# Sign-based causal attention followed by a normalised, capacity-limited expert feed-forward layer

A Trainium2 kernel in raw Bass, and a series of changes to it. Each change is traced through the code, then its result is given.

For each of four batches the kernel runs 40 attention steps `(g, j)`: TensorE forms scores from sign-valued queries and keys in PSUM banks 0 to 3, ScalarE and VectorE turn them into a high and a low part of the weights in `hl_ring`, and TensorE sums the weighted values in banks 4 and 5. VectorE adds the residual and takes row statistics, GpSimd computes the reciprocal deviations, ScalarE normalises, and each token is routed to one of 32 experts and scattered into a DRAM buffer with a capacity of 320 rows per expert. The second phase loads each expert's rows and weights and runs gate, up and down products, with a second normalisation before the results are written out. Every engine has its own instruction stream, and tables such as `SUM`, `STATS` and `KEY` give the step at which side work is issued. Only explicit semaphore waits order the engines and the DMA queues.

## The inputs

The reference program's inputs, by name, type and shape:

~~~text
L0_attn_x: float32 [4, 2048, 256]
L0_attn_bv_q: float32 [256]
L0_attn_bv_k: float32 [256]
L0_attn_bv_v: float32 [256]
L0_ffn_w_router: float32 [256, 32]
L0_ffn_w_gate: float32 [32, 256, 256]
L0_ffn_w_up: float32 [32, 256, 256]
L0_ffn_w_down: float32 [32, 256, 256]
~~~

## The kernel

This version passes the check below. Parts that the changes do not touch are left out, as marked.

~~~python
from contextlib import ExitStack
import numpy as np
import concourse.bass as bass
from concourse import mybir
ALU = mybir.AluOpType
ACT = mybir.ActivationFunctionType
AX_X = mybir.AxisListType.X
F32 = mybir.dt.float32
F32R = mybir.dt.float32r
BF16 = mybir.dt.bfloat16
U32 = mybir.dt.uint32
P = 128
EPS = 1e-5
MASKED = -30000.0
SKIP = 65536.0
NOBODY = 1 << 20
GT = 4
GQ = GT * P
WRING = 5
SB = 4
PV = SB
SUM = {0: (4, 4), 1: (13, 13), 2: (23, 24), 3: (40, 41)}
ROWS = {0: 5, 1: 13, 2: 24, 3: 41}
STATS = {3: 1, 0: 6, 1: 17, 2: 25}
NORM = {3: (6, 6, 7, 7), 0: (10, 11, 11, 11), 1: (21, 22, 23, 23), 2: (30, 31, 31, 32)}
TURN = {3: 5, 0: 11, 1: 20, 2: 29}
COPY = {3: 9, 0: 14, 1: 23, 2: 33}
ROUTE = {3: 6, 0: 12, 1: 24, 2: 30}
LCOPY = {3: 9, 0: 16, 1: 28, 2: 34}
LTURN = {3: 6, 0: 13, 1: 26, 2: 31}
PICK = {3: 9, 0: 16, 1: 29, 2: 33}
COUNT = {3: 8, 0: 17, 1: 28, 2: 34}
EXPS = {3: 14, 0: 18, 1: 31, 2: 35}
PLACE = {3: 11, 0: 20, 1: 30, 2: 38}
GATE = {3: (14, 15), 0: (18, 19), 1: (30, 30), 2: (37, 39)}
AHEAD = (0, 1)
SIGN = {2: 0, 3: 17, 0: 25, 1: 37}
PREP = {2: 6, 3: 17, 0: 35, 1: 36}
QUERY = {2: 7, 3: 20, 0: 26, 1: 39}
KEY = {1: (1, 3), 2: (8, 10), 3: (26, 27), 0: (31, 33)}
VHIGH = {2: 13, 3: 26, 0: 34, 1: 39}
def kernel_body(nc, x, bv_q, bv_k, bv_v, w_router, w_gate, w_up, w_down, out):
    B, T, D = x.shape
    E, _, F = w_gate.shape
    NT = B * T // P
    NG = T // GQ
    DC, FC = D // P, F // P
    N_TOK = B * T
    CAP = -(-5 * N_TOK // (4 * E))
    ROW = D + 2
    CT = -(-CAP // P)
    CFULL = CAP // P
    CREST = CAP - CFULL * P
    SLOTS = E * CAP
    ZR = 2
    assert NG == 4 and DC == 2 and FC == 2 and NT == 64 and CREST > 0 and E == 32
    STEPS = [(g, j) for g in range(NG) for j in range(GT * g + GT)]
    OFF = [0, 4, 12, 24]
    NS = len(STEPS)
    END = [OFF[g] + GT * g + GT for g in range(NG)]
    U = 4
    assert (E - 4) % U == 0
    out_rows = out.rearrange("b t d -> (b t) d")
    buf = nc.dram_tensor("expert_rows", [SLOTS, ROW], F32)
    buf_rows = buf.ap()
    with ExitStack() as ctx:
        def sb(name, shape, dt):
            return ctx.enter_context(nc.sbuf_tensor(name, shape, dt))
        def sem(name):
            return ctx.enter_context(nc.semaphore(name))
        ps = ctx.enter_context(nc.psum_tensor("ps", [P, 8, 512], F32))
# ... lines 72 to 111 left out
        UR = 2 * U
        raw = xall[:, 0:6 * UR, :].rearrange("p (s k) f -> p s k f", k=6)
        WK = 5
        w_h, w_l = (v_hl[:, n, 0:WK * 3, :].rearrange("p (s k) f -> p s k f", s=3) for n in range(2))
        r_flat = hl_ring[:, :, :, :].rearrange("p a r t -> p (a r t)")
        XN = DC * 2 * CAP
        x_h, x_l = (r_flat[:, n * 2 * XN:(n + 1) * 2 * XN].rearrange("p (s k t) -> p s k t", s=2, t=2 * CAP)
                    for n in range(2))
        HN = FC * CAP
# ... lines 121 to 126 left out
        RO = CT * ROW
        res_odd = xs[:, :, :, :].rearrange("p s t w -> p (s t w)")[:, RO:RO + GT * D]\
            .rearrange("p (i d) -> p i d", d=D)
        res = (res_even, res_odd)
        z = sb("z", [P, 3, CT, D], F32)
        o_third = sb("o_third", [P, CT, D], F32)
        v_f32 = z[:, :, :, :].rearrange("p a t d -> p (a t) d")[:, 0:GT, :]
        zst = sb("zst", [P, CT, 6], F32)
        zmv = sb("zmv", [P, 3, CT, 2], F32)
        zrs = sb("zrs", [P, 3, 4, CT], F32)
        zq = sb("zq", [P, 5, CT], F32)
        NIDS = 2 * U
        ids = sb("ids", [P, NIDS, CT], U32)
        o_s = (alone[:, 0, 0:CT, :], alone[:, 1, 0:CT, :], o_third[:, :, :])
        x_in = [sem(f"x_in{q}") for q in range(NG)]
        bvec_in = sem("bvec_in")
        bv_row_in = sem("bv_row_in")
        w_r_in = sem("w_r_in")
        zero_step = sem("zero_step")
        zero_out = sem("zero_out")
        consts = sem("consts")
        consts_step = sem("consts_step")
        table_ready = sem("table_ready")
        bsgn_ready = sem("bsgn_ready")
        bv_row_ready = sem("bv_row_ready")
        qksgn_ready = sem("qksgn_ready")
        sgn_ready = sem("sgn_ready")
        vs_ready = sem("vs_ready")
        vs_first = sem("vs_first")
        vh_first = sem("vh_first")
        v_first = sem("v_first")
        vh_ready = sem("vh_ready")
# ... lines 159 to 225 left out
        def atleast(eng, s, value, settle=False):
            if isinstance(value, int) and value <= 0:
                return
            if settle and not isinstance(value, int):
                value = eng.to_reg(value)
                eng.wait_ge(consts, 11)
            eng.wait_ge(s, value)
        block = ctx.enter_context(nc.Block(no_gpsimd_drain=True))
        M0, M1 = 6, 7
        RN = 8
        logits = ps[:, M0, 0:GT * E].rearrange("p (i e) -> p i e", e=E)
        own_pos, over = (ps[:, M0, (GT + n) * E:(GT + n) * E + GT] for n in range(2))
        def x1_by_act(G, tiles):
            return G * GT + (min(tiles, GT // 2) if isinstance(G, int) and G == B * NG - 1 else tiles)
        def tiles_of(e):
            return range(CFULL + e % 2)
        def tiles_to(e):
            return (2 * CFULL + 1) * (e // 2) + CFULL * (e % 2)
        def stored(e):
            return 16 * sum(len(tiles_of(o)) for o in range(e % 3, e + 1, 3))
        def turned_cols(e):
            return (e % 2) * CAP, (e % 2) * CAP + CAP
        def sums(e, t):
            if e == E - 1 and t == 1:
                return ps[:, 0, 0:D]
            return ps[:, 6 + t // 2, (t % 2) * D:(t % 2 + 1) * D]
        def rest_cols(e):
            return (0, CREST) if e % 2 else (CFULL * P, CAP)
        def own_cols(e):
            return (CREST, CAP) if e % 2 else (0, CFULL * P)
        def cols(k):
            g, j = STEPS[k]
            return g, j, max(0, j - GT * g) * P
        @block.sync
        def _(sp):
            def load_x(b, q):
                src = x[b, q * GQ:(q + 1) * GQ, :].rearrange("(i p) d -> p i d", p=P)
                sp.dma_start(xall[:, bass.ds(b * (T // P) + GT * q, GT), :], src).then_inc(x_in[q], 16)
            load_x(0, 0)
            sp.dma_start(bv_row[:, :], bv_v.partition_broadcast(P)).then_inc(bv_row_in, 16)
            for n, v in enumerate((bv_q, bv_k)):
                sp.dma_start(bvec[:, n, :], v.rearrange("(c p) -> p c", p=P),
                             allow_slow_non_contiguous=True).then_inc(bvec_in, 16)
            load_x(0, 1)
            sp.dma_start(w_r[:, :, :], w_router.rearrange("(c p) e -> p c e", p=P)).then_inc(w_r_in, 16)
# ... lines 271 to 276 left out
            def store_alone(G, par):
                atleast(sp, alone_ready, G + 1)
                dst = out_rows[bass.ds(G * GQ, GQ), :].rearrange("(i p) d -> p i d", p=P)
                sp.dma_start(dst, alone[:, par, :, :]).then_inc(alone_out[par], 16)
            def turn_signs(b, q):
                sp.wait_ge(sgn_ready, b * NG + q + 1)
                sp.wait_ge(scores_ready, (b - 1) * NS + min(NS, OFF[3] + GT * q + GT))
                sp.dma_start(q_t[:, q, :, :].rearrange("p c (i t) -> p (c i) t", t=P),
                             sgn[:, :, :, :].rearrange("p c i d -> p (c i d)"), transpose=True).then_inc(qt_in, 16)
            def next_x(b, q):
                sp.wait_ge(v_ready, (b - 1) * NG + q + 1)
                sp.wait_ge(sgn_ready, (b - 1) * NG + q + 1)
                load_x(b, q)
            for b in range(1, B):
                G = (b - 1) * NG
# ... lines 292 to 305 left out
            def load_raw(e):
                for n, w in enumerate((w_gate, w_up, w_down)):
                    sp.dma_start(raw[:, e % UR, 2 * n:2 * n + 2, :],
                                 w[e].rearrange("(c p) f -> p c f", p=P)).then_inc(raw_in[e % UR], 16)
# ... lines 310 to 315 left out
            def load_xs(e):
                rows = buf_rows[e * CAP:e * CAP + CFULL * P, :]
                sp.dma_start(xs[:, e % U, 0:CFULL, :], rows.rearrange("(i p) w -> p i w", p=P))\
                    .then_inc(xs_in[e % U], 16)
            def load_ids(e):
# ... lines 321 to 324 left out
                if e % 2:
                    for h in range(2):
                        rows = buf_rows[(e - 1 + h) * CAP + CFULL * P:(e + h) * CAP, D + 1:D + 2].bitcast(U32)
                        sp.dma_start(ids[h * CREST:(h + 1) * CREST, o, CFULL:CT], rows,
                                     allow_slow_non_contiguous=True).then_inc(ids_in[o], 16)
            def load_rest(m):
                for h in range(2):
                    e = 2 * m + h
                    sp.dma_start(xs[h * CREST:(h + 1) * CREST, m % U, CFULL, :],
                                 buf_rows[e * CAP + CFULL * P:(e + 1) * CAP, :]).then_inc(rest_in[m % U], 16)
            last = (B - 1) * NG
            for e in range(U, UR):
# ... lines 337 to 342 left out
            load_xs(0)
            sp.dma_start(xs[CREST:2 * CREST, 0, CFULL, :], buf_rows[CAP + CFULL * P:2 * CAP, :]).then_inc(rest_in[0], 16)
            load_xs(1)
            store_alone(last + NG - 1, (NG - 1) % 2)
# ... lines 347 to 370 left out
        def _(pool):
# ... lines 372 to 376 left out
            g_.memset(ident[:, :], 0.0).then_inc(consts_step, 1)
            g_.memset(identb[:, :], 0.0).then_inc(consts_step, 1)
            g_.memset(tri[:, :], 1.0).then_inc(consts_step, 1)
            g_.memset(maskb[:, :], 0.0).then_inc(consts_step, 1)
            g_.memset(onesb[:, :], 1.0).then_inc(consts, 1)
            g_.memset(mhalf[:, :], -0.5).then_inc(consts, 1)
# ... lines 383 to 397 left out
            def values_signed(b, q):
                atleast(pool, x_in[q], (b + 1) * 16, settle=True)
                atleast(pool, v_ready, b * NG + q, settle=True)
                g_.tensor_tensor(v_f32, xall[:, bass.ds(b * (T // P) + GT * q, GT), :],
                                 bv_row[:, :].unsqueeze(1).broadcast_to([P, GT, D]), ALU.mult).then_inc(vs_ready, 1)
            def values_low(b, q):
                sl = slice(GT * q, GT * q + GT)
                atleast(pool, vh_ready, b * NG + q + 1, settle=True)
                g_.tensor_tensor(v_hl[:, 1, sl, :], v_f32, v_hl[:, 0, sl, :].bitcast(F32), ALU.subtract)\
                    .then_inc(v_ready, 1)
            def rstd(G, par):
# ... lines 409 to 412 left out
                var = mv[:, :, 1]
                g_.tensor_scalar(small[:, 0, :], var, EPS, None, ALU.add).then_inc(rstd_step, 1)
                g_.tensor_tensor(small[:, 6, :], mv[:, :, 0], mone[:, :], ALU.mult).then_inc(rstd_step, 1)
                atleast(pool, rstd_step, base + 2, settle=True)
# ... lines 417 to 422 left out
                atleast(pool, rstd_step, base + 6, settle=True)
                g_.tensor_scalar(small[:, 4, :], small[:, 3, :], EPS / 4, None, ALU.add).then_inc(rstd_step, 1)
                atleast(pool, rstd_step, base + 7, settle=True)
                g_.tensor_tensor(small[:, 5, :], small[:, 4, :], mhalf[:, :], ALU.pow).then_inc(rstd_step, 1)
# ... lines 427 to 433 left out
            def token_numbers(G, par):
                g_.tensor_copy(xrow[:, par, :, D + 1].bitcast(U32), tok[:, :]).then_inc(tok_step, 1)
                atleast(pool, tok_step, G * 2 + 1, settle=True)
                g_.tensor_scalar(tok[:, :], tok[:, :], float(GQ), None, ALU.add).then_inc(tok_step, 1)
                atleast(pool, tok_step, G * 2 + 2, settle=True)
            def scatter(G, par):
                atleast(pool, gate_ready, G + 1, settle=True)
                atleast(pool, slot_ready, G + 1, settle=True)
                for i in range(GT):
                    g_.indirect_dma_start(
                        out=buf_rows, out_offset=bass.IndirectOffsetOnAxis(ap=slot[:, par, i:i + 1], axis=0),
                        in_=xrow[:, par, i, :], in_offset=None, bounds_check=SLOTS - 1,
                        oob_is_err=False).then_inc(scattered[par], 16)
            def batch(b, first, last):
                n = b * NG
                if not first:
                    rstd(n - 1, 1)
                    values_low(b, 1)
                    rows_alone(n - 1, 2 * b - 1, 1)
                    token_numbers(n - 1, 1)
                rstd(n, 0)
                values_signed(b, 2)
                values_low(b, 2)
                rows_alone(n, 2 * b, 0)
                token_numbers(n, 0)
                if not first:
                    scatter(n - 1, 1)
                rstd(n + 1, 1)
                values_signed(b, 3)
                if first:
                    pool.wait_ge(zero_out, 16 * (SLOTS // (P * ZR)))
                rows_alone(n + 1, 2 * b, 1)
                token_numbers(n + 1, 1)
                scatter(n, 0)
                rstd(n + 2, 0)
                values_low(b, 3)
                if not last:
                    values_signed(b + 1, 0)
                rows_alone(n + 2, 2 * b + 1, 0)
                token_numbers(n + 2, 0)
                scatter(n + 1, 1)
                if not last:
                    values_low(b + 1, 0)
                    pool.wait_ge(gate_step, 3 * (n + 2) + 2)
                    values_signed(b + 1, 1)
                if not last:
                    scatter(n + 2, 0)
            pool.wait_ge(consts, 11)
            pool.wait_ge(bv_row_ready, 1)
            pool.wait_ge(x_in[0], 16)
            g_.tensor_tensor(v_f32[:, 0:1, :], xall[:, 0:1, :], bv_row[:, :].unsqueeze(1), ALU.mult)\
                .then_inc(vs_first, 1)
            pool.wait_ge(key_first, 1)
            g_.tensor_tensor(v_f32[:, 1:GT, :], xall[:, 1:GT, :],
                             bv_row[:, :].unsqueeze(1).broadcast_to([P, GT - 1, D]), ALU.mult).then_inc(vs_ready, 1)
            pool.wait_ge(v_first, 1)
            pool.wait_ge(v_ready, 1)
            values_signed(0, 1)
            values_low(0, 1)
            batch(0, True, False)
            for b in range(1, B - 1):
                batch(b, False, False)
            batch(B - 1, False, True)
            last = (B - 1) * NG
            def second_rstd(R, n):
                e, p = R * U + n, n % 2
                ct, q = CFULL + p, e % 3
                pool.wait_ge(zmv_ready, tiles_to(e + 1))
                g_.tensor_scalar(zrs[:, q, 0, 0:ct], zmv[:, q, 0:ct, 1], EPS / 4, None, ALU.add).then_inc(zr_step, 1)
                g_.tensor_tensor(zrs[:, q, 3, 0:ct], zmv[:, q, 0:ct, 0], mone[:, 0:ct], ALU.mult).then_inc(zr_step, 1)
                pool.wait_ge(zr_step, 3 * e + 2)
# ... lines 505 to 542 left out
            for R in range((E - 4) // U):
                for n in range(3, 3 + U):
                    turn(R, n)
            RL = (E - 4) // U
            turn(RL, 3)
            store(RL, 1, range(1))
            second_rstd(RL, 2)
            store(RL, 1, tiles_of(1)[1:])
            store(RL, 2, tiles_of(2))
            store(RL, 3, tiles_of(3))
            for o in range(E - 3, E):
                pool.wait_ge(os_out[o % 3], stored(o))
        @block.scalar
        def _(act):
            s_ = nc.scalar
            act.wait_ge(consts, 11)
            s_.activation(spare[:, :], spare[:, :], ACT.Sigmoid).then_inc(table_ready, 1)
            def signs(b, q):
                act.wait_ge(x_in[q], (b + 1) * 16)
                if b > 0:
                    atleast(act, qt_in, 16 * ((b - 1) * NG + q))
                atleast(act, sgn_turned, min(b * NG + q, NG))
                s_.activation(sgn[:, :, :, :].rearrange("p c i d -> p i c d"),
                              xall[:, bass.ds(b * (T // P) + GT * q, GT), :].rearrange("p i (c d) -> p i c d", d=P),
                              ACT.Sign)\
                    .then_inc(sgn_ready, 1)
            def values_high(b, q):
                act.wait_ge(vs_ready, b * NG + q + 1)
                atleast(act, pv_done, (b - 1) * NS + OFF[3] + GT * q + GT)
                s_.activation(v_hl[:, 0, GT * q:GT * q + GT, :], v_f32, ACT.Copy).then_inc(vh_ready, 1)
            def weights(b, k):
                g, j, lo = cols(k)
# ... lines 575 to 581 left out
            def normalise(G, turn, par, tiles=range(GT)):
                act.wait_ge(rstd_step, G * RN + 4)
                atleast(act, scattered[par], turn * 16 * GT)
                for i in tiles:
                    s_.activation(xrow[:, par, i, 0:D], res[par][:, i, :], ACT.Identity,
                                  bias=small[:, 7, i:i + 1], scale=small[:, 1, i:i + 1]).then_inc(x1_ready, 1)
            def copy_x1t(G, chunks=range(DC)):
                act.wait_ge(x1_turned, G + 1)
                atleast(act, lgt_done, G)
                for c in chunks:
                    s_.activation(x1_t[:, c, :], ps[:, M0 + c, :], ACT.Copy).then_inc(x1t_ready, 1)
            def copy_lgt(G):
                act.wait_ge(lgt_done, G + 1)
                atleast(act, logits_done, G)
                s_.activation(lg_t[:, :], ps[:, M0, 0:P], ACT.Copy).then_inc(lgt_ready, 1)
            def gates(G):
                act.wait_ge(below_ready, G + 1)
                atleast(act, gate_ready, G)
                s_.activation(sg[:, 0, :, :], below[:, :, :], ACT.Sigmoid).then_inc(sg_ready, 1)
                s_.activation(sg[:, 1, :, :], below[:, :, :], ACT.Sigmoid, scale=-1.0).then_inc(sg_ready, 1)
            def high_weights(R, n):
                e, s, p = R * U + n, (R * U + n) % UR, n % 2
                act.wait_ge(raw_in[s], 48 * (e // UR + 1))
                atleast(act, y_done, tiles_to(e - 2) if e > 2 else 0)
                atleast(act, wl_ready, e - 2)
                s_.activation(w_h[:, e % 3, :, :], raw[:, s, 0:WK, :], ACT.Copy).then_inc(wh_ready, 1)
            def batch(b, first, last):
                for k in range(NS):
                    weights(b, k)
                    for g in (3, 0, 1, 2):
                        if g == 3 and first:
                            continue
                        bb = b - 1 if g == 3 else b
                        turn = 2 * b + {3: -1, 0: 0, 1: 0, 2: 1}[g]
                        for i in range(GT):
                            if k == NORM[g][i]:
                                normalise(bb * NG + g, turn, g % 2, range(i, i + 1))
                        if k == COPY[g]:
                            copy_x1t(bb * NG + g)
                        if k == LCOPY[g]:
                            copy_lgt(bb * NG + g)
                        if k == EXPS[g]:
                            gates(bb * NG + g)
                    if first and k == 0:
                        signs(0, 1)
                    if first and k == 5:
                        values_high(0, 1)
                    for q in range(NG):
                        if q in AHEAD and last:
                            continue
                        bb = b + 1 if q in AHEAD else b
                        if k == (max(SIGN[q], 4) if first else SIGN[q]):
                            signs(bb, q)
                        if k == VHIGH[q]:
                            values_high(bb, q)
                    if last and k in (NS - 4, NS - 2):
                        act.wait_ge(pv_done, (B - 1) * NS + OFF[3] + 2 * WK)
                        high_weights(0, (k - NS + 4) // 2)
            signs(0, 0)
            act.wait_ge(bvec_in, 32)
            s_.activation(bsgn[:, :, :], bvec[:, :, :], ACT.Sign).then_inc(bsgn_ready, 1)
            act.wait_ge(bv_row_in, 16)
            s_.activation(bv_row[:, :], bv_row[:, :], ACT.Sign).then_inc(bv_row_ready, 1)
            act.wait_ge(qksgn_ready, 1)
            act.wait_ge(qt_ready, 1)
            s_.activation(k_t[:, 0, 0:GQ], q_t[:, 0, 0, :], ACT.Copy, scale=qk_sgn[:, 0:1]).then_inc(kt_ready, 1)
            act.wait_ge(vs_first, 1)
            s_.activation(v_hl[:, 0, 0:1, :], v_f32[:, 0:1, :], ACT.Copy).then_inc(vh_first, 1)
            batch(0, True, False)
            for b in range(1, B - 1):
# ... lines 652 to 663 left out
            for par in range(2):
                act.wait_ge(scattered[par], 16 * GT * B * NG // 2)
            act.dma_start(xs[0:CREST, 0, CFULL, :], buf_rows[CFULL * P:CAP, :]).then_inc(rest_in[0], 16)
            def high_x(R, n):
                e, p = R * U + n, n % 2
# ... lines 669 to 678 left out
            def silu(R, n, f):
                e = R * U + n
                act.wait_ge(gu_done, FC * e + f + 1)
                atleast(act, hp_ready if f == 0 else h_ready, e)
                s_.activation(act_s[:, f, :], ps[:, 2 + 2 * f, 0:CAP], ACT.Silu).then_inc(silu_ready, 1)
            def high_hidden(R, n):
# ... lines 685 to 687 left out
                atleast(act, y_done, tiles_to(e - 1) if e > 1 else 0)
                s_.activation(act_q[:, e % U, :], ps[:, 3, slice(*rest_cols(e))], ACT.Copy).then_inc(hr_ready, 1)
                s_.activation(act_r[:, p, 0, :], ps[:, 3, lo:hi], ACT.Copy).then_inc(hh_ready, 1)
            def second_norm(R, n):
                e, p = R * U + n, n % 2
# ... lines 693 to 718 left out
            RL = (E - 4) // U
# ... lines 720 to 728 left out
        def _(pe):
            mm = nc.tensor.matmul
            def keep_warm(n, bank=0, moving=q_t[:, 0, 0, :]):
                for _ in range(n):
                    mm(ps[:, bank, 0:moving.shape[-1]], onesb[:, :], moving, start=True, stop=True)
            def scores(b, k):
                g, j, lo = cols(k)
                n = b * NS + k
                if j == 0:
                    if b == 0:
                        pe.wait_ge(qt_ready, g + 1)
                    else:
                        pe.wait_ge(qt_in, 16 * ((b - 1) * NG + g + 1))
                if j == GT * g:
                    if n == 0:
                        pe.wait_ge(key_first, 1)
                    pe.wait_ge(kt_ready, DC * (b * NG + g + 1) - 1)
                atleast(pe, al_ready, n - SB + 1)
                o = ps[:, k % SB, lo:GQ]
                diag = j >= GT * g
                if diag:
                    mm(ps[:, k % SB, lo:lo + P], identb[:, :], maskb[:, :], start=True, stop=False,
                       skip_group_check=True)
                for c in range(DC):
                    last = mm(o, k_t[:, c, j * P:(j + 1) * P], q_t[:, g, c, lo:GQ],
                              start=(c == 0 and not diag), stop=(c == DC - 1), skip_group_check=diag)
                last.then_inc(scores_ready, 1)
            def values(b, k):
                g, j, lo = cols(k)
                n = b * NS + k
                r = k % WRING
                if n == 0:
                    pe.wait_ge(v_first, 1)
                elif n == 1 or j == GT * g:
                    pe.wait_ge(v_ready, b * NG + g + 1)
                pe.wait_ge(ah_ready, n + 1)
                pe.wait_ge(al_ready, n + 1)
                for i in range(lo // P, GT):
                    if j == 0 and i % 2 == 0:
                        atleast(pe, res_ready, (b * NG + g - 1) * GT + i + 2)
                    o = ps[:, PV + i // 2, (i % 2) * D:(i % 2 + 1) * D]
                    ah = hl_ring[:, 0, r, i * P:(i + 1) * P]
                    al = hl_ring[:, 1, r, i * P:(i + 1) * P]
                    mm(o, ah, v_hl[:, 0, j, :], start=(j == 0 and i % 2 == 0), stop=False, skip_group_check=True)
                    mm(o, ah, v_hl[:, 1, j, :], start=False, stop=False, skip_group_check=True)
                    last = mm(o, al, v_hl[:, 0, j, :], start=False, stop=(j == GT * g + i), skip_group_check=True)
                last.then_inc(pv_done, 1)
            def turn_signs(b, q):
# ... lines 777 to 779 left out
                for c in range(DC):
                    for i in range(GT):
                        last = nc.tensor.transpose(o[:, c, i * P:(i + 1) * P], sgn[:, c, i, :],
                                                   identb[:, :])
                last.then_inc(sgn_turned, 1)
            def turn_x1(G, par):
                for i in range(GT):
# ... lines 787 to 803 left out
            def turn_logits(G):
                pe.wait_ge(lgt_ready, G + 1)
                nc.tensor.transpose(ps[:, M0, 0:GT * E], lg_t[:, :], ident[:, :]).then_inc(logits_done, 1)
            def counts(G):
# ... lines 808 to 815 left out
                mm(logits, onesb[:, :], rows[:, GT, :].unsqueeze(1).broadcast_to([P, GT, E]), start=False, stop=True,
                   skip_group_check=True).then_inc(counts_done, 1)
            def batch(b, first, last):
                for k in range(NS):
                    if first and k < 2:
                        values(0, k)
                        if k == 0:
                            turn_signs(0, 1)
                        else:
                            scores(0, SB)
                            scores(0, SB + 1)
                    else:
                        if k + SB < NS:
                            scores(b, k + SB)
                        elif not last:
                            scores(b + 1, k + SB - NS)
                        values(b, k)
                    for g in (3, 0, 1, 2):
                        if g == 3 and first:
                            continue
                        G = (b - 1 if g == 3 else b) * NG + g
                        if k == TURN[g]:
                            prepared = NG if b > 0 else 2 + sum(PREP[q] < k for q in (2, 3))
                            atleast(pe, slot_ready, G)
                            pe.wait_ge(qt_ready, prepared)
                            turn_x1(G, g % 2)
                        if k == ROUTE[g]:
                            router(G)
                        if k == LTURN[g]:
                            turn_logits(G)
                        if k == COUNT[g]:
                            counts(G)
                    for q in range(NG):
                        if first and k == PREP[q] and q not in AHEAD:
                            pe.wait_ge(qt_ready, q)
                            turn_signs(0, q)
            pe.wait_ge(consts, 11)
# ... lines 853 to 862 left out
            G = B * NG - 1
            pe.wait_ge(al_ready, B * NS)
            keep_warm(22)
            pe.wait_ge(slot_ready, G)
            for c in range(DC):
                for i in (2, 0, 3, 1):
# ... lines 869 to 872 left out
                    turned = nc.tensor.transpose(ps[:, M0 + c, i * P:(i + 1) * P],
                                                 xrow[:, 1, i, c * P:(c + 1) * P], ident[:, :])
                turned.then_inc(x1_turned, 1)
            router(G)
            turn_logits(G)
# ... lines 878 to 912 left out
                        wh = w_h[:, e % 3, 2 * u + c, f * P:(f + 1) * P]
                        wl = w_l[:, e % 3, 2 * u + c, f * P:(f + 1) * P]
                        mm(o, wh, xh[:, c, :], start=(c == 0), stop=False)
                        mm(o, wl, xh[:, c, :], start=False, stop=False)
                if f == 0:
                    pe.wait_ge(xl_ready, e + 1)
                for u in range(2):
                    o = ps[:, 2 + 2 * f + u, 0:CAP]
                    for c in range(DC):
                        wh = w_h[:, e % 3, 2 * u + c, f * P:(f + 1) * P]
                        last = mm(o, wh, xl[:, c, :], start=False, stop=(c == DC - 1))
                last.then_inc(gu_done, 1)
            def down(R, n):
                e, s, p = R * U + n, (R * U + n) % UR, n % 2
                pe.wait_ge(hl_ready, e + 1)
                pe.wait_ge(h_ready, e + 1)
                pe.wait_ge(raw_in[s], 48 * (e // UR + 1))
                atleast(pe, z_step, tiles_to(e))
                wh, wl = w_h[:, e % 3, 4, :], w_l[:, e % 3, 4, :]
                lo, hi = own_cols(e)
                for t in range(CFULL):
                    o = sums(e, t)
                    at, ah = slice(t * P, t * P + P), slice(lo + t * P, lo + t * P + P)
                    mm(o, act_r[:, p, 0, at], wh, start=(t == 0 or e == E - 1), stop=False, skip_group_check=True)
                    mm(o, act_r[:, p, 0, at], wl, start=False, stop=False, skip_group_check=True)
                    mm(o, act_r[:, p, 1, at], wh, start=False, stop=False, skip_group_check=True)
                    last = mm(o, act_h[:, p, ah], raw[:, s, 5, :], start=False, stop=True, skip_group_check=True)
                    last.then_inc(y_done, 1)
                if p == 1:
                    pe.wait_ge(hr_ready, e + 1)
                    for f in range(FC):
                        for m in (e - 1, e):
                            rows = slice((m % 2) * CREST, (m % 2) * CREST + CREST)
                            h = act_q[:, m % U, :] if f == 0 else act_h[:, m % 2, slice(*rest_cols(m))]
                            last = mm(ps[rows, 7, 0:D], h, raw[:, m % UR, 4 + f, :], start=(f == 0), stop=(f == FC - 1),
                                      skip_group_check=True)
                    last.then_inc(y_done, 1)
            def turn(R, n, ahead=True):
                gate_up(R, n, 0)
                if ahead:
                    turn_x(R, n + 1)
# ... lines 954 to 966 left out
            RL = (E - 4) // U
# ... lines 968 to 971 left out
        def _(dve):
            v_ = nc.vector
            dve.wait_ge(bsgn_ready, 1)
            v_.tensor_tensor(qk_sgn[:, :], bsgn[:, 0, :], bsgn[:, 1, :], ALU.mult).then_inc(qksgn_ready, 1)
            v_.memset(hot[:, 0, GT, :], 0.0).then_inc(seen_ready, 1)
            dve.wait_ge(qksgn_ready, 1)
            dve.wait_ge(consts, 11)
            def queries(b, q):
                n = b * NG + q
                dve.wait_ge(sgn_turned, n + 1)
                o = ps[:, M1, :].bitcast(BF16).rearrange("p (c t) -> p c t", c=DC)
                v_.tensor_copy(q_t[:, q, :, :], o).then_inc(qt_ready, 1)
            def keys(b, q, c):
                if b == 0:
                    dve.wait_ge(qt_ready, q + 1)
                else:
                    dve.wait_ge(qt_in, 16 * ((b - 1) * NG + q + 1))
                v_.tensor_scalar(k_t[:, c, q * GQ:(q + 1) * GQ], q_t[:, q, c, :], qk_sgn[:, c:c + 1], None, ALU.mult)\
                    .then_inc(kt_ready, 1)
            def low(b, k):
                g, j, lo = cols(k)
                n = b * NS + k
                r = k % WRING
                dve.wait_ge(ah_ready, n + 1)
                dve.wait_ge(a_ready, n + 1)
                atleast(dve, pv_done, n - WRING + 1)
                v_.tensor_tensor(hl_ring[:, 1, r, lo:GQ], ps[:, k % SB, lo:GQ],
                                 hl_ring[:, 0, r, lo:GQ].bitcast(F32), ALU.subtract).then_inc(al_ready, 1)
            def residual(G, i, done, par):
                dve.wait_ge(pv_done, done)
                atleast(dve, x1_ready, (G - 1) * GT)
                v_.tensor_tensor(res[par][:, i:i + 2, :], ps[:, PV + i // 2, :].rearrange("p (i d) -> p i d", d=D),
                                 xall[:, bass.ds(G * GT + i, 2), :], ALU.add).then_inc(res_ready, 2)
            def row_statistics(G, i, par):
                dve.wait_ge(res_ready, G * GT + i + 2)
                for t in (i, i + 1):
                    v_.bn_stats(stats[:, par, t, :], res[par][:, t, :]).then_inc(stats_step, 1)
            def statistics(G, par):
                row_statistics(G, GT - 2, par)
                dve.wait_ge(stats_step, (G + 1) * GT)
                atleast(dve, rstd_step, G * RN, settle=True)
                for i in range(GT):
                    v_.bn_aggr(mv[:, i, :], stats[:, par, i, :]).then_inc(mv_ready, 1)
            SN = 7
# ... lines 1016 to 1064 left out
            def place_and_gate(G, par):
# ... lines 1066 to 1072 left out
                dve.wait_ge(gate_step, 3 * G + 1)
                v_.tensor_scalar(rt[:, 1, :], rt[:, 1, :], 2.0, None, ALU.mult).then_inc(gate_step, 1)
                dve.wait_ge(route_step, base + 1)
                v_.tensor_scalar(over, own_pos, CAP + 0.5, SKIP, ALU.is_gt, ALU.mult).then_inc(route_step, 1)
                v_.scalar_tensor_tensor(out=rt[:, 0, :], in0=topd[:, :], scalar=-float(CAP), in1=own_pos,
                                        op0=ALU.mult, op1=ALU.add).then_inc(route_step, 1)
                dve.wait_ge(gate_step, 3 * G + 2)
                v_.reciprocal(xrow[:, par, :, D], rt[:, 1, :]).then_inc(gate_ready, 1)
                dve.wait_ge(route_step, base + 3)
                v_.scalar_tensor_tensor(out=slot[:, par, :], in0=rt[:, 0, :], scalar=E * CAP - 1.0, in1=over,
                                        op0=ALU.add, op1=ALU.add).then_inc(slot_ready, 1)
            def low_weights(R, n):
                e, s, p = R * U + n, (R * U + n) % UR, n % 2
                dve.wait_ge(wh_ready, e + 1)
                v_.tensor_tensor(w_l[:, e % 3, :, :], raw[:, s, 0:WK, :], w_h[:, e % 3, :, :].bitcast(F32),
                                 ALU.subtract).then_inc(wl_ready, 1)
            def add_pair(b, g, i):
                residual(b * NG + g, i, b * NS + END[g] - GT + i + 2, g % 2)
            def batch(b, first, last):
                for k in range(NS):
                    low(b, k)
                    if first and k == 0:
                        dve.wait_ge(vh_ready, 1)
                        v_.tensor_tensor(v_hl[:, 1, 1:GT, :], v_f32[:, 1:GT, :], v_hl[:, 0, 1:GT, :].bitcast(F32),
                                         ALU.subtract).then_inc(v_ready, 1)
                    if first and k == 2:
                        queries(0, 1)
                    for g in range(NG):
                        for i in (0, 2):
                            if k == SUM[g][i // 2]:
                                add_pair(b, g, i)
                            if k + NS == SUM[g][i // 2] and not first:
                                add_pair(b - 1, g, i)
                        if k == ROWS[g]:
                            row_statistics(b * NG + g, 0, g % 2)
                        if k + NS == ROWS[g] and not first:
                            row_statistics((b - 1) * NG + g, 0, g % 2)
                    for g in (3, 0, 1, 2):
                        if g == 3 and first:
                            continue
                        G = (b - 1 if g == 3 else b) * NG + g
                        if k == STATS[g]:
                            statistics(G, g % 2)
                        if k in (PICK[g], PICK[g] + 1):
                            pick(G, k - PICK[g])
                        late = last and g == NG - 2
                        if k == PLACE[g] and not late:
                            place(G, g % 2)
                        for part in range(2):
                            if k == GATE[g][part] and not (late and part == 1):
                                gate(G, g % 2, part)
                    for q in range(NG):
                        if first and k == QUERY[q] and q not in AHEAD:
                            queries(0, q)
                        for c in range(DC):
                            if k == (max(KEY[q][c], 3) if first else KEY[q][c]) and not (q == 0 and last):
                                keys(b + 1 if q == 0 else b, q, c)
            queries(0, 0)
            dve.wait_ge(qt_ready, 1)
            v_.tensor_scalar(k_t[:, 1, 0:GQ], q_t[:, 0, 1, :], qk_sgn[:, 1:2], None, ALU.mult).then_inc(key_first, 1)
            dve.wait_ge(vh_first, 1)
            v_.tensor_tensor(v_hl[:, 1, 0:1, :], v_f32[:, 0:1, :], v_hl[:, 0, 0:1, :].bitcast(F32), ALU.subtract)\
                .then_inc(v_first, 1)
            dve.wait_ge(vs_ready, 1)
            v_.tensor_copy(v_hl[:, 0, 1:GT, :], v_f32[:, 1:GT, :]).then_inc(vh_ready, 1)
            batch(0, True, False)
            for b in range(1, B - 1):
                batch(b, False, False)
            batch(B - 1, False, True)
            G = B * NG - 1
            residual(G, 0, B * NS - GT + 2, 1)
            row_statistics(G, 0, 1)
            residual(G, 2, B * NS, 1)
            statistics(G, 1)
            place(G - 1, 0)
            dve.wait_ge(rstd_step, G * RN + 2 + 1)
            dve.wait_ge(scattered[1], (2 * B - 1) * 16 * GT)
            for i in range(GT // 2, GT):
                v_.tensor_scalar(xrow[:, 1, i, 0:D], res[1][:, i, :], mv[:, i, 0:1], small[:, 1, i:i + 1],
                                 ALU.subtract, ALU.mult).then_inc(x1_late, 1)
# ... lines 1153 to 1164 left out
            def low_x(R, n):
# ... lines 1166 to 1170 left out
                v_.tensor_tensor(x_l[:, e // 2 % 2, :, lo:lo + w], ps[:, 0:DC, 0:w],
                                 x_h[:, e // 2 % 2, :, lo:lo + w].bitcast(F32), ALU.subtract).then_inc(xl_ready, 1)
            def hidden(R, n, f):
                e, p = R * U + n, n % 2
# ... lines 1175 to 1178 left out
                else:
                    atleast(dve, y_done, tiles_to(e if p == 0 else e - 1))
                    v_.tensor_tensor(act_h[:, p, :], act_s[:, f, :], up, ALU.mult).then_inc(h_ready, 1)
            def low_hidden(R, n):
                e, p = R * U + n, n % 2
# ... lines 1184 to 1187 left out
            def z_statistics(e, t):
                dve.wait_ge(z_step, tiles_to(e) + t + 1)
                v_.bn_stats(zst[:, t, :], z[:, e % 3, t, :]).then_inc(zst_step, 1)
            def combine(R, n, between=None):
                e, p = R * U + n, n % 2
                m, q = e // 2, e % 3
# ... lines 1194 to 1197 left out
                for t in tiles_of(e):
                    rows = xs[:, m % U if t == CFULL else e % U, t, :]
                    dve.wait_ge(y_done, tiles_to(e) + (t + 1 if t == CFULL or e == E - 1 else CFULL))
                    v_.scalar_tensor_tensor(out=z[:, q, t, :], in0=sums(e, t),
                                            scalar=rows[:, D:D + 1], in1=rows[:, 0:D],
# ... lines 1203 to 1238 left out
            RL = (E - 4) // U
# ... lines 1240 to 1242 left out
            dve.wait_ge(zmv_ready, tiles_to(E))
            v_.tensor_scalar(zq[:, 0, :], zmv[:, (E - 1) % 3, :, 1], EPS / 4, None, ALU.add).then_inc(zq_step, 1)
            dve.wait_ge(root_ready, 1)
            v_.reciprocal(zq[:, 2, :], zq[:, 1, :]).then_inc(zq_step, 1)
# ... lines 1247 to 1261 left out
_INS = ["L0_attn_x", "L0_attn_bv_q", "L0_attn_bv_k", "L0_attn_bv_v", "L0_ffn_w_router", "L0_ffn_w_gate",
        "L0_ffn_w_up", "L0_ffn_w_down"]
_OUTS = [((4, 2048, 256), "float32")]
def kernel(**inputs):
# ... lines 1266 to 1271 left out
    for name in _INS:
        a = _np.ascontiguousarray(inputs[name])
        arrays[f"in_{name}_dram"] = a
        args.append(nc.dram_tensor(f"in_{name}_dram", a.shape, _mybir.dt.from_np(a.dtype), kind="ExternalInput").ap())
    for i, (shape, dtype) in enumerate(_OUTS):
        dt = _mybir.dt.from_np(_np.dtype(dtype))
        args.append(nc.dram_tensor(f"out_{i}_dram", shape, dt, kind="ExternalOutput").ap())
# ... lines 1279 to 1283 left out
~~~

## The check

Each version is built for the chip and then run in the instruction-level simulator with its race detector on. The run must end, and the outputs must be finite and agree with the reference within bounds. A version can fail by a data race (a PSUM bank conflict among them), a semaphore race, a deadlock, NaN or inf, wrong values, a read of memory that it has not written, or a refusal by the build. The simulator fills memory that was never written with NaN and refuses most reads of bytes that still belong to an earlier tile.

## Change 1, to the kernel above

~~~diff
--- before.py
+++ after.py
@@ -19,8 +19,7 @@
 WRING = 5
 SB = 4
 PV = SB
-SUM = {0: (4, 4), 1: (13, 13), 2: (23, 24), 3: (40, 41)}
-ROWS = {0: 5, 1: 13, 2: 24, 3: 41}
+SUM = {0: (4, 4), 1: (13, 13), 2: (23, 24), 3: (40, 40)}
 STATS = {3: 1, 0: 6, 1: 17, 2: 25}
 NORM = {3: (6, 6, 7, 7), 0: (10, 11, 11, 11), 1: (21, 22, 23, 23), 2: (30, 31, 31, 32)}
 TURN = {3: 5, 0: 11, 1: 20, 2: 29}
@@ -37,7 +36,7 @@
 SIGN = {2: 0, 3: 17, 0: 25, 1: 37}
 PREP = {2: 6, 3: 17, 0: 35, 1: 36}
 QUERY = {2: 7, 3: 20, 0: 26, 1: 39}
-KEY = {1: (1, 3), 2: (8, 10), 3: (26, 27), 0: (31, 33)}
+KEY = {1: (1, 3), 2: (8, 10), 3: (24, 24), 0: (31, 33)}
 VHIGH = {2: 13, 3: 26, 0: 34, 1: 39}
 def kernel_body(nc, x, bv_q, bv_k, bv_v, w_router, w_gate, w_up, w_down, out):
     B, T, D = x.shape
@@ -484,6 +483,7 @@
             g_.tensor_tensor(v_f32[:, 0:1, :], xall[:, 0:1, :], bv_row[:, :].unsqueeze(1), ALU.mult)\
                 .then_inc(vs_first, 1)
             pool.wait_ge(key_first, 1)
+            pool.wait_ge(x_in[0], 16)
             g_.tensor_tensor(v_f32[:, 1:GT, :], xall[:, 1:GT, :],
                              bv_row[:, :].unsqueeze(1).broadcast_to([P, GT - 1, D]), ALU.mult).then_inc(vs_ready, 1)
             pool.wait_ge(v_first, 1)
@@ -555,6 +555,10 @@
         @block.scalar
         def _(act):
             s_ = nc.scalar
+            for n, v in enumerate((bv_q, bv_k)):
+                act.dma_start(bvec[:, n, :], v.rearrange("(c p) -> p c", p=P),
+                              allow_slow_non_contiguous=True).then_inc(bvec_in, 16)
+            act.dma_start(bv_row[:, :], bv_v.partition_broadcast(P)).then_inc(bv_row_in, 16)
             act.wait_ge(consts, 11)
             s_.activation(spare[:, :], spare[:, :], ACT.Sigmoid).then_inc(table_ready, 1)
             def signs(b, q):
@@ -746,12 +750,11 @@
                 atleast(pe, al_ready, n - SB + 1)
                 o = ps[:, k % SB, lo:GQ]
                 diag = j >= GT * g
-                if diag:
-                    mm(ps[:, k % SB, lo:lo + P], identb[:, :], maskb[:, :], start=True, stop=False,
-                       skip_group_check=True)
                 for c in range(DC):
                     last = mm(o, k_t[:, c, j * P:(j + 1) * P], q_t[:, g, c, lo:GQ],
-                              start=(c == 0 and not diag), stop=(c == DC - 1), skip_group_check=diag)
+                              start=(c == 0), stop=(c == DC - 1 and not diag))
+                if diag:
+                    last = mm(ps[:, k % SB, lo:lo + P], identb[:, :], maskb[:, :], start=False, stop=True)
                 last.then_inc(scores_ready, 1)
             def values(b, k):
                 g, j, lo = cols(k)
@@ -1088,6 +1091,8 @@
                                  ALU.subtract).then_inc(wl_ready, 1)
             def add_pair(b, g, i):
                 residual(b * NG + g, i, b * NS + END[g] - GT + i + 2, g % 2)
+                if i > 0:
+                    row_statistics(b * NG + g, i - 2, g % 2)
             def batch(b, first, last):
                 for k in range(NS):
                     low(b, k)
@@ -1103,10 +1108,6 @@
                                 add_pair(b, g, i)
                             if k + NS == SUM[g][i // 2] and not first:
                                 add_pair(b - 1, g, i)
-                        if k == ROWS[g]:
-                            row_statistics(b * NG + g, 0, g % 2)
-                        if k + NS == ROWS[g] and not first:
-                            row_statistics((b - 1) * NG + g, 0, g % 2)
                     for g in (3, 0, 1, 2):
                         if g == 3 and first:
                             continue
~~~

The change moves the first row statistics into `add_pair`, retimes `SUM` and `KEY`, adds the diagonal mask after the scores, and also issues the bias loads from the scalar queue. Two things are to be checked: whether the waits on `bvec_in` and `bv_row_in` cover every load into `bvec` and `bv_row`, and whether the mask matmul adds onto the finished scores in `ps`.

SP still issues two loads into `bvec[:, n, :]` and one into `bv_row`, and the scalar queue now issues the same three at the head of its block. No wait stands between the two sets. The Trainium skill's page "DMA: Bandwidth & Descriptors" states that only a waited completion semaphore orders DMAs across queues. The SP and ACT loads therefore write the same bytes of `bvec` unordered, a data race. Four loads of 16 also let `act.wait_ge(bvec_in, 32)` pass on both copies of `bvec[:, 0, :]` while `bvec[:, 1, :]` is missing.

`bv_row` carries a second fault: `act.wait_ge(bv_row_in, 16)` passes on one load, ACT writes the signs in place, and the other load can overwrite them. On ACT that load stands behind both `bvec` loads, which already conflict.

The mask place holds. The score matmuls write `lo:GQ` from `start=True`, which sets the written bits there. The mask covers `lo:lo + P` with `start=False`, so it adds, and it carries the `scores_ready` increment.

Verdict: it fails with a data race.

Result: the version failed with a data race.

~~~text
RaceCondition: Single-core race (core 0)
WRITE(bvec) without proper synchronization with prior op WRITE(bvec) that updates bvec_in to 16, but this WRITE only waited on bvec_in >= 0. Both are SDMA packets (numbered per (queue, engine) ring, over the whole run, in the order their producers registered them): prior is packets on HWDGE queue of Activation (qActDynamicHW) engines 0,1,2,3,4,5,6,7,8,9,10,11,12,13,14,15 (#0 on engine 0); current is packets on HWDGE queue of SP (qSPDynamicHW) engines 0,1,2,3,4,5,6,7,8,9,10,11,12,13,14,15 (#2 on engine 0): different DMA queues, and nothing but a waited semaphore orders packets across queues. Re [cut]
[cut]
~~~

## Change 2, to the kernel above

~~~diff
--- before.py
+++ after.py
@@ -19,8 +19,7 @@
 WRING = 5
 SB = 4
 PV = SB
-SUM = {0: (4, 4), 1: (13, 13), 2: (23, 24), 3: (40, 41)}
-ROWS = {0: 5, 1: 13, 2: 24, 3: 41}
+SUM = {0: (4, 4), 1: (13, 13), 2: (23, 24), 3: (40, 40)}
 STATS = {3: 1, 0: 6, 1: 17, 2: 25}
 NORM = {3: (6, 6, 7, 7), 0: (10, 11, 11, 11), 1: (21, 22, 23, 23), 2: (30, 31, 31, 32)}
 TURN = {3: 5, 0: 11, 1: 20, 2: 29}
@@ -37,7 +36,7 @@
 SIGN = {2: 0, 3: 17, 0: 25, 1: 37}
 PREP = {2: 6, 3: 17, 0: 35, 1: 36}
 QUERY = {2: 7, 3: 20, 0: 26, 1: 39}
-KEY = {1: (1, 3), 2: (8, 10), 3: (26, 27), 0: (31, 33)}
+KEY = {1: (1, 3), 2: (8, 10), 3: (24, 24), 0: (31, 33)}
 VHIGH = {2: 13, 3: 26, 0: 34, 1: 39}
 def kernel_body(nc, x, bv_q, bv_k, bv_v, w_router, w_gate, w_up, w_down, out):
     B, T, D = x.shape
@@ -746,12 +745,11 @@
                 atleast(pe, al_ready, n - SB + 1)
                 o = ps[:, k % SB, lo:GQ]
                 diag = j >= GT * g
-                if diag:
-                    mm(ps[:, k % SB, lo:lo + P], identb[:, :], maskb[:, :], start=True, stop=False,
-                       skip_group_check=True)
                 for c in range(DC):
                     last = mm(o, k_t[:, c, j * P:(j + 1) * P], q_t[:, g, c, lo:GQ],
-                              start=(c == 0 and not diag), stop=(c == DC - 1), skip_group_check=diag)
+                              start=(c == 0), stop=(c == DC - 1 and not diag))
+                if diag:
+                    last = mm(ps[:, k % SB, lo:lo + P], identb[:, :], maskb[:, :], start=False, stop=True)
                 last.then_inc(scores_ready, 1)
             def values(b, k):
                 g, j, lo = cols(k)
@@ -925,17 +923,26 @@
             def down(R, n):
                 e, s, p = R * U + n, (R * U + n) % UR, n % 2
                 pe.wait_ge(hl_ready, e + 1)
-                pe.wait_ge(h_ready, e + 1)
+                if e < E - 1:
+                    pe.wait_ge(h_ready, e + 1)
                 pe.wait_ge(raw_in[s], 48 * (e // UR + 1))
                 atleast(pe, z_step, tiles_to(e))
                 wh, wl = w_h[:, e % 3, 4, :], w_l[:, e % 3, 4, :]
                 lo, hi = own_cols(e)
+                if e == E - 1:
+                    for t in range(CFULL):
+                        at = slice(t * P, t * P + P)
+                        mm(sums(e, t), act_r[:, p, 0, at], wh, start=True, stop=False, skip_group_check=True)
+                        mm(sums(e, t), act_r[:, p, 0, at], wl, start=False, stop=False, skip_group_check=True)
+                        mm(sums(e, t), act_r[:, p, 1, at], wh, start=False, stop=False, skip_group_check=True)
+                    pe.wait_ge(h_ready, e + 1)
                 for t in range(CFULL):
                     o = sums(e, t)
                     at, ah = slice(t * P, t * P + P), slice(lo + t * P, lo + t * P + P)
-                    mm(o, act_r[:, p, 0, at], wh, start=(t == 0 or e == E - 1), stop=False, skip_group_check=True)
-                    mm(o, act_r[:, p, 0, at], wl, start=False, stop=False, skip_group_check=True)
-                    mm(o, act_r[:, p, 1, at], wh, start=False, stop=False, skip_group_check=True)
+                    if e < E - 1:
+                        mm(o, act_r[:, p, 0, at], wh, start=(t == 0), stop=False, skip_group_check=True)
+                        mm(o, act_r[:, p, 0, at], wl, start=False, stop=False, skip_group_check=True)
+                        mm(o, act_r[:, p, 1, at], wh, start=False, stop=False, skip_group_check=True)
                     last = mm(o, act_h[:, p, ah], raw[:, s, 5, :], start=False, stop=True, skip_group_check=True)
                     last.then_inc(y_done, 1)
                 if p == 1:
@@ -1088,6 +1095,8 @@
                                  ALU.subtract).then_inc(wl_ready, 1)
             def add_pair(b, g, i):
                 residual(b * NG + g, i, b * NS + END[g] - GT + i + 2, g % 2)
+                if i > 0:
+                    row_statistics(b * NG + g, i - 2, g % 2)
             def batch(b, first, last):
                 for k in range(NS):
                     low(b, k)
@@ -1103,10 +1112,6 @@
                                 add_pair(b, g, i)
                             if k + NS == SUM[g][i // 2] and not first:
                                 add_pair(b - 1, g, i)
-                        if k == ROWS[g]:
-                            row_statistics(b * NG + g, 0, g % 2)
-                        if k + NS == ROWS[g] and not first:
-                            row_statistics((b - 1) * NG + g, 0, g % 2)
                     for g in (3, 0, 1, 2):
                         if g == 3 and first:
                             continue
~~~

The change adds the mask after the scores, moves row statistics into `add_pair`, retimes `SUM` and `KEY`, and runs the last expert's `act_r` products before its `h_ready` wait. Two things are to be checked: whether the mask matmul accumulates onto its columns before `scores_ready` rises, and whether both `sums(e, t)` regions are free and keep their partial sums until the `act_h` products.

On a diagonal step two score matmuls write `lo:GQ`, the first with `start=True`, which leaves the written bits of those columns set. The mask covers the subset `lo:lo + P` with `start=False`, so it adds. It is the `last` that raises `scores_ready`, and the Trainium skill's page "TensorE: Matmul & The Clock Gate" states that matmuls complete in program order, so the sum is whole by then.

For `e` = 31, `sums` names bank 6 for `t` = 0 and bank 0 for `t` = 1. The `z_step` wait for `tiles_to(31)` = 5·15 + 2 = 77 covers every earlier tile read from bank 6. Bank 0 held the last expert's turned rows, and `gate_up` has already waited for `xl_ready` 32. The `hl_ready` wait for `act_r` still comes first. A `start=True` clears bits in its own bank only, so opening `t` = 1 keeps the sum of `t` = 0. Between these products and the `act_h` ones stands only the `h_ready` wait, and `combine` waits for `y_done`.

`add_pair` (for the last group, the lines after the batches) and `statistics` issue two `bn_stats` each, so `stats_step` still gains 4 per group. `SUM[3]` = `(40, 40)` falls on step 0 of the next batch, before `STATS[3]` = 1, and `KEY[3]` at 24 precedes the key wait of step 36.

Verdict: it passes the check.

Result: the version passed the check.

## Change 3, to the kernel above

~~~diff
--- before.py
+++ after.py
@@ -19,8 +19,7 @@
 WRING = 5
 SB = 4
 PV = SB
-SUM = {0: (4, 4), 1: (13, 13), 2: (23, 24), 3: (40, 41)}
-ROWS = {0: 5, 1: 13, 2: 24, 3: 41}
+SUM = {0: (4, 4), 1: (13, 13), 2: (23, 24), 3: (40, 40)}
 STATS = {3: 1, 0: 6, 1: 17, 2: 25}
 NORM = {3: (6, 6, 7, 7), 0: (10, 11, 11, 11), 1: (21, 22, 23, 23), 2: (30, 31, 31, 32)}
 TURN = {3: 5, 0: 11, 1: 20, 2: 29}
@@ -37,7 +36,7 @@
 SIGN = {2: 0, 3: 17, 0: 25, 1: 37}
 PREP = {2: 6, 3: 17, 0: 35, 1: 36}
 QUERY = {2: 7, 3: 20, 0: 26, 1: 39}
-KEY = {1: (1, 3), 2: (8, 10), 3: (26, 27), 0: (31, 33)}
+KEY = {1: (1, 3), 2: (8, 10), 3: (24, 24), 0: (31, 33)}
 VHIGH = {2: 13, 3: 26, 0: 34, 1: 39}
 def kernel_body(nc, x, bv_q, bv_k, bv_v, w_router, w_gate, w_up, w_down, out):
     B, T, D = x.shape
@@ -746,12 +745,11 @@
                 atleast(pe, al_ready, n - SB + 1)
                 o = ps[:, k % SB, lo:GQ]
                 diag = j >= GT * g
-                if diag:
-                    mm(ps[:, k % SB, lo:lo + P], identb[:, :], maskb[:, :], start=True, stop=False,
-                       skip_group_check=True)
                 for c in range(DC):
                     last = mm(o, k_t[:, c, j * P:(j + 1) * P], q_t[:, g, c, lo:GQ],
-                              start=(c == 0 and not diag), stop=(c == DC - 1), skip_group_check=diag)
+                              start=(c == 0), stop=(c == DC - 1 and not diag))
+                if diag:
+                    last = mm(ps[:, k % SB, lo:lo + P], identb[:, :], maskb[:, :], start=False, stop=True)
                 last.then_inc(scores_ready, 1)
             def values(b, k):
                 g, j, lo = cols(k)
@@ -1088,6 +1086,8 @@
                                  ALU.subtract).then_inc(wl_ready, 1)
             def add_pair(b, g, i):
                 residual(b * NG + g, i, b * NS + END[g] - GT + i + 2, g % 2)
+                if i > 0:
+                    row_statistics(b * NG + g, i - 2, g % 2)
             def batch(b, first, last):
                 for k in range(NS):
                     low(b, k)
@@ -1103,10 +1103,6 @@
                                 add_pair(b, g, i)
                             if k + NS == SUM[g][i // 2] and not first:
                                 add_pair(b - 1, g, i)
-                        if k == ROWS[g]:
-                            row_statistics(b * NG + g, 0, g % 2)
-                        if k + NS == ROWS[g] and not first:
-                            row_statistics((b - 1) * NG + g, 0, g % 2)
                     for g in (3, 0, 1, 2):
                         if g == 3 and first:
                             continue
~~~

The change adds the diagonal mask after the score matmuls instead of before, moves the first row statistics from `ROWS` into `add_pair`, and retimes `SUM` and `KEY`. Two things are to be checked: whether `stats_step` rises by exactly `GT` per group before `statistics` aggregates, and whether the mask matmul with `start=False` adds onto the scores in columns `lo:lo + P`.

Each group but the last meets `add_pair` with `i` = 0 and `i` = 2, and only the second call issues `row_statistics` for tiles 0 and 1, two increments of `stats_step`. `statistics` adds tiles 2 and 3, two more. The last group takes the same four from the lines after the batches. The total through group G is (G + 1)·4, exactly what `statistics` awaits, and each group's second pair comes after the previous group's `statistics` (4 after 1, 13 after 6, 24 after 17, 40 after 25), so every `bn_stats` is finished before `bn_aggr`. `SUM[3]` = `(40, 40)` lands at step 0 of the next batch, before `STATS[3]` = 1. Reuse of `stats[:, par]` is ordered too: `residual` waits for `x1_ready` at (G − 1)·`GT`, which needs group G − 2 normalised, hence aggregated. `KEY[3]` at 24 follows `QUERY[3]` at 20 in the first batch (in later ones `keys` waits for `qt_in`) and precedes the key wait of step 36.

On a diagonal step the first score matmul has `start=True` over `lo:GQ` and the second adds to it, so the written bits of `lo:lo + P` are set on all 128 partitions. The mask with `start=False` adds there and leaves the other columns alone. As `last`, it carries `scores_ready`, and matmuls finish in program order.

Verdict: it passes the check.

Result: the version passed the check.

## Change 4, on top of change 3

~~~diff
--- before.py
+++ after.py
@@ -745,11 +745,12 @@
                 atleast(pe, al_ready, n - SB + 1)
                 o = ps[:, k % SB, lo:GQ]
                 diag = j >= GT * g
+                if diag:
+                    mm(ps[:, k % SB, lo:lo + P], identb[:, :], maskb[:, :], start=True, stop=False,
+                       skip_group_check=True)
                 for c in range(DC):
                     last = mm(o, k_t[:, c, j * P:(j + 1) * P], q_t[:, g, c, lo:GQ],
-                              start=(c == 0), stop=(c == DC - 1 and not diag))
-                if diag:
-                    last = mm(ps[:, k % SB, lo:lo + P], identb[:, :], maskb[:, :], start=False, stop=True)
+                              start=(c == 0 and not diag), stop=(c == DC - 1), skip_group_check=diag)
                 last.then_inc(scores_ready, 1)
             def values(b, k):
                 g, j, lo = cols(k)
~~~

The change puts the diagonal mask matmul back in front of the score matmuls, where it opens the accumulation and the scores follow with `start=False`. Two things are to be checked: whether the columns of `ps` past `lo + P`, which the mask does not write, receive the scores without stale data, and whether the `scores_ready` increment follows every matmul of the sum.

Before anything is written, `atleast(pe, al_ready, n - SB + 1)` shows that the bank's previous step has been read. The mask matmul then writes `lo:lo + P` on all 128 partitions with `start=True`. The Trainium skill's page "PSUM — Partial Sum Buffer" states that such a matmul clears the written bits of its whole 2 KiB bank on the quadrants it writes. Afterwards the bits are set in `lo:lo + P` and clear in `lo + P:GQ`.

The score matmul for `c` = 0 has `start=False` over `lo:GQ`. It adds to the mask where the bit is set and overwrites where it is clear, so old data past `lo + P` is replaced. The one for `c` = 1 finds every bit set and adds everywhere. At `lo` = 384 the mask already reaches `GQ` and no such columns exist. Off the diagonal, `c` = 0 has `start=True` itself.

`last` is the matmul for `c` = `DC - 1`, the third on a diagonal step. Matmuls complete in program order, so its one increment of `scores_ready` follows the mask and both products. Each step still raises the semaphore once.

Verdict: it passes the check.

Result: the version passed the check.

## Change 5, on top of change 3

~~~diff
--- before.py
+++ after.py
@@ -1123,14 +1123,15 @@
                         for c in range(DC):
                             if k == (max(KEY[q][c], 3) if first else KEY[q][c]) and not (q == 0 and last):
                                 keys(b + 1 if q == 0 else b, q, c)
-            queries(0, 0)
-            dve.wait_ge(qt_ready, 1)
-            v_.tensor_scalar(k_t[:, 1, 0:GQ], q_t[:, 0, 1, :], qk_sgn[:, 1:2], None, ALU.mult).then_inc(key_first, 1)
+            turned = ps[:, M1, :].bitcast(BF16)[:, 0:GQ]
+            dve.wait_ge(sgn_turned, 1)
+            v_.tensor_copy(q_t[:, 0, 1, :], turned).then_inc(qt_ready, 1)
+            v_.tensor_scalar(k_t[:, 1, 0:GQ], turned, qk_sgn[:, 1:2], None, ALU.mult).then_inc(key_first, 1)
+            dve.wait_ge(vs_first, 1)
+            v_.tensor_copy(v_hl[:, 0, 0:1, :], v_f32[:, 0:1, :]).then_inc(vh_first, 1)
             dve.wait_ge(vh_first, 1)
             v_.tensor_tensor(v_hl[:, 1, 0:1, :], v_f32[:, 0:1, :], v_hl[:, 0, 0:1, :].bitcast(F32), ALU.subtract)\
                 .then_inc(v_first, 1)
-            dve.wait_ge(vs_ready, 1)
-            v_.tensor_copy(v_hl[:, 0, 1:GT, :], v_f32[:, 1:GT, :]).then_inc(vh_ready, 1)
             batch(0, True, False)
             for b in range(1, B - 1):
                 batch(b, False, False)
~~~

The change rewrites the vector engine's start-up to take one query chunk and its key directly from PSUM, copies the first value tile there, and drops the copy of the remaining tiles. Two things are to be checked: whether `q_t[:, 0, :, :]` holds both correct chunks before its readers pass `qt_ready`, and whether `v_hl[:, 0, 1:GT, :]` is written and `vh_ready` reaches each awaited value.

`queries(0, 0)` copied the whole bank into `q_t[:, 0, :, :]`, both chunks at once, and then raised `qt_ready`. Its replacement copies 512 columns into `q_t[:, 0, 1, :]` and raises `qt_ready` to 1, with nothing put in for `q_t[:, 0, 0, :]`. ACT passes `act.wait_ge(qt_ready, 1)` and reads `q_t[:, 0, 0, :]` for `k_t[:, 0, 0:GQ]`, which is memory never written. The copied half is also the wrong one: in the `(c t)` layout of `queries`, columns `0:GQ` are chunk 0.

The value side holds further faults. `v_hl[:, 0, 0:1, :]` now has two unordered writers, DVE and ACT, but ACT's copy stands behind its `q_t` read. The copy into `v_hl[:, 0, 1:GT, :]` is gone, and with it the first `vh_ready`. At `k` = 0 of the batch DVE waits for `vh_ready` 1; ACT's `values_high(0, 1)` needs `vs_ready` 2, Pool's `values_signed(0, 1)` needs `v_ready` 1, and DVE raises that only after its own wait. This circle lies in the batch, after the start-up read of `q_t`.

Verdict: it reads memory that it has not written, or goes out of bounds.

Result: the version read memory that it had not written, or went out of bounds.

~~~text
RuntimeError: Attempt to read data for sbuf tensor q_t (id: 25) accessed memory that's uninitialized
~~~
